# A change to a kernel

A Trainium2 kernel in raw Bass. Each change is traced through the code before it is run; then its result is given, and at the end why.

## The inputs

From the reference program:

~~~python
kernel_name = 'mk_decoder_postln_d1_seqx_r4_445c36'
~~~

The reference program's inputs, by name, type and shape:

~~~text
x: float32 [4, 512, 512]
ctx_1024: float32 [4, 512, 256]
L0_attn_log_decay: float32 [16]
L0_attn_Wq: float32 [512, 512]
L0_attn_Wk: float32 [512, 512]
L0_attn_Wv: float32 [512, 512]
L0_attn_Wo: float32 [512, 512]
L0_attn_Wg1: float32 [512, 32]
L0_attn_Wg2: float32 [32, 512]
L0_attn_norm_w: float32 [512]
L0_xattn_Wq: float32 [128, 256]
L0_xattn_bq: float32 [128]
L0_xattn_Wk: float32 [128, 256]
L0_xattn_bk: float32 [128]
L0_ffn_gate_w: float32 [512, 1536]
L0_ffn_up_w: float32 [512, 1536]
L0_ffn_down_w: float32 [1536, 512]
L0_ffn_gate_scale: float32 [1536]
L0_ffn_up_scale: float32 [1536]
L0_ffn_down_scale: float32 [512]
~~~

## The kernel

This version passes the check below. Parts that the changes do not touch are left out, as marked.

~~~python
from contextlib import ExitStack
import concourse.bass as bass
from concourse import mybir
F32 = mybir.dt.float32
F32R = mybir.dt.float32r
F16 = mybir.dt.float16
BF16 = mybir.dt.bfloat16
U32 = mybir.dt.uint32
I32 = mybir.dt.int32
ALU = mybir.AluOpType
ACT = mybir.ActivationFunctionType
AX_X = mybir.AxisListType.X
P = 128
B, N, D = 4, 512, 512
H, HD = 16, 32
C = N // P
K = D // P
G = K
# ... lines 19 to 27 left out
PA_USES = C + C + 2 * G
B5_USES = 1 + 3 * G
# ... lines 30 to 33 left out
def build(nc, x, ctx_in, ld, wq, wk, wv, wo, wg1, wg2, nw, xwq, xbq, xwk, xbk,
# ... lines 35 to 42 left out
    with ExitStack() as top:
# ... lines 44 to 56 left out
        with ExitStack() as ph:
# ... lines 58 to 60 left out
            for w in ("wq", "wk", "wv"):
# ... lines 62 to 81 left out
            state = s1("state", [P, C - 1, HD])
            state_d = s1("state_d", [P, HD])
            state_bd = s1("state_bd", [P, C - 1, J, HD])
            decay = s1("decay", [P, G, J, P])
            qdec = s1("qdec", [P, G, P])
            kdec = s1("kdec", [P, G, P])
            cdec = s1("cdec", [P, G, HD])
# ... lines 89 to 108 left out
            ldp = s1("ldp", [P, G])
            ldn = s1("ldn", [P, G])
            ld127 = s1("ld127", [P, G])
            nw_p = s1("nw_p", [P, K])
            wq_raw = wdn[:, 4:12, :].rearrange("p f d -> p (f d)").bitcast(F32).rearrange("p (k d) -> p k d", k=K)
            wk_raw = v[:]
# ... lines 115 to 122 left out
            wq_loaded, wk_loaded, wv_loaded, wo_loaded = (
                sem("wq_loaded"), sem("wk_loaded"), sem("wv_loaded"), sem("wo_loaded"))
# ... lines 125 to 129 left out
            wqk_hi_done, wqk_lo_done, wvo_hi_done, wg_hi_done, wlo_done = (
                sem("wqk_hi_done"), sem("wqk_lo_done"), sem("wvo_hi_done"), sem("wg_hi_done"), sem("wlo_done"))
# ... lines 132 to 134 left out
            y_loaded = [sem(f"y{i}_loaded") for i in range(2)]
            x1_stored = [sem(f"x1_{i}_stored") for i in range(2)]
            raw_loaded = [sem(f"raw{i}_loaded") for i in range(2)]
            magic_exp, magic_ready, raw_added, prep_done = (
                sem("magic_exp"), sem("magic_ready"), sem("raw_added"), sem("prep_done"))
            pa_ps, pa_done, xth_done, tanh_done = sem("pa_ps"), sem("pa_done"), sem("xth_done"), sem("tanh_done")
            b5_ps, b5_done, g1h_done = sem("b5_ps"), sem("b5_done"), sem("g1h_done")
            qhi_done, q_split, khi_done, k_split = sem("qhi_done"), sem("q_split"), sem("khi_done"), sem("k_split")
            kd_ready, qd_ready = sem("kd_ready"), sem("qd_ready")
            sc_ps, probs_done, pv_done, og_done = sem("sc_ps"), sem("probs_done"), sem("pv_done"), sem("og_done")
            state_step, state_ready = sem("state_step"), sem("state_ready")
            sq_ready, ss_ready = sem("sq_ready"), sem("ss_ready")
            ss_scaled, rs_ready, ogn_ready = sem("ss_scaled"), sem("rs_ready"), sem("ogn_ready")
            ot_ps, oth_done, ot_done, wo_ps, y_done = (
                sem("ot_ps"), sem("oth_done"), sem("ot_done"), sem("wo_ps"), sem("y_done"))
# ... lines 150 to 157 stand in the diff
                return PA_USES * b + n + 1
            def pa_read(b, n):
                return 2 + PA_USES * b + n + 1
            G1, KN, ST, GA = 0, 1, 2, 3
            def b5_result(b, n):
                return B5_USES * b + n + 1
            def b5_free(b, n):
                return B5_USES * b + n + 1
            def b5_read(b, n):
                return 1 + B5_USES * b + n + 1
            def heads(b, nb):
# ... lines 169 to 198 stand in the diff
                return st
# ... lines 200 to 209 stand in the diff
                    ("X", "at", 2, 3), ("X", "squares"), ("X", "x1t", 0, 1), ("turned", b, 0), ("X", "x1t", 2, 3), ("out", b, 0),
                    ("turned", b, 1), ("X", "xm", 0), ("out", b, 1), ("turned", b, 2), ("X", "xm", 1), ("out", b, 2),
# ... lines 212 to 218 stand in the diff
                with eng.Fori(0, B - 1) as i:
                    for st in heads(i, i + 1) + outputs_and_values(i, i + 1):
                        stage(*st)
                for st in last_batch():
                    if st[0] == "X":
                        x_stage(0, st[1:])
                    else:
                        stage(*st)
                pipeline(eng, x_stage, inner_tile, down_tile)
            def run_loads(sp, stage, first_loads, loop):
# ... lines 229 to 235 stand in the diff
                with sp.Fori(0, B - 1) as i:
                    for st in heads(i, i + 1) + outputs_and_values(i, i + 1):
                        stage(*st)
                for st in last_batch():
                    if st[0] == "X":
                        x_stage(0, st[1:])
                    else:
                        stage(*st)
                loop()
        with ExitStack() as ph:
            def s2(name, shape, dt=F32):
                return sb(name, shape, dt, ph)
            xw_raw = s2("xw_raw", [P, 2, CTX])
            cn = s2("cn", [P, C, CTX])
            xw_hi = s2("xw_hi", [P, 2, KC, P], F32R)
# ... lines 251 to 329 left out
            def sync_phase2(sp):
                def first_loads():
                    sp.wait_ge(pa_ps, PA_USES * (B + 1))
                    sp.dma_start(xw_raw[:, 0, :], xwq).then_inc(xw_loaded, 16)
                    sp.dma_start(xw_raw[:, 1, :], xwk).then_inc(xw_loaded, 16)
                    sp.dma_start(cn[:], ctx_t[0]).then_inc(cn_loaded, 16)
                    for s in x1_stored:
                        sp.wait_ge(s, 16 + 32)
                    for t in range(C):
                        sp.dma_start(x1n[:, t, :], x1_dram[t]).then_inc(x1_loaded[t], 16)
                    sp.dma_start(xb[:, 0:1], xbq.rearrange("(p a) -> p a", a=1)).then_inc(xb_loaded, 16)
                    sp.dma_start(xb[:, 1:2], xbk.rearrange("(p a) -> p a", a=1)).then_inc(xb_loaded, 16)
                    sp.dma_start(gs[:], gate_s.rearrange("(f p) -> p f", p=P), allow_slow_non_contiguous=True).then_inc(sc_loaded, 16)
                    sp.dma_start(us[:], up_s.rearrange("(f p) -> p f", p=P), allow_slow_non_contiguous=True).then_inc(sc_loaded, 16)
                def store(i, t):
                    sp.wait_ge(out_ready, i * C + t + 1)
                    sp.dma_start(out_t[i * C + t], y3[:, t, :]).then_inc(out_stored[t], 16)
                def loop():
                    sp.wait_ge(x1_ready, B * C)
                    sp.dma_start(down_b[:], down_s.rearrange("(a n) -> a n", a=1).to_broadcast([P, D])
                                 ).then_inc(down_loaded, 16)
                    for s in x1_stored:
                        sp.wait_ge(s, 16 + 16 * B * C // 2)
                    with sp.Fori(0, B - 1) as i:
                        sp.wait_ge(xp_ps, xp_result(i, CT + KC - 1))
                        sp.dma_start(cn[:], ctx_t[i + 1]).then_inc(cn_loaded, 16)
                        for t in range(C):
                            sp.wait_ge(xp_done, xp_read(i, XM + t))
                            sp.dma_start(x1n[:, t, :], x1_dram[(i + 1) * C + t]).then_inc(x1_loaded[t], 16)
# ... lines 359 to 362 left out
                    for t in range(C):
                        sp.wait_ge(out_stored[t], 16 * (B + 1))
                return first_loads, loop
            def gpsimd_phase2(pool):
# ... lines 367 to 373 left out
                def x_stage(b, st):
                    if st[0] == "weights":
                        pool.sem_inc(flo_done, 2)
# ... lines 377 to 380 left out
                    elif st[0] == "squares":
                        pool.wait_ge(og_done, 1 + B * G)
# ... lines 383 to 405 left out
            def scalar_phase2(act):
# ... lines 407 to 411 left out
                def x_stage(b, st):
# ... lines 413 to 418 left out
                    elif st[0] == "squares":
                        act.wait_ge(og_done, 1 + B * G)
# ... lines 421 to 466 left out
            def tensor_phase2(pe):
                def column_norms():
                    pe.wait_ge(const2, 3)
                    pe.wait_ge(og_done, 1 + B * G)
# ... lines 471 to 483 left out
                def three(out_, a_hi, a_lo, b_hi, b_lo, ks):
                    for k in ks:
                        for q, (a, bb) in enumerate(((a_hi, b_hi), (a_hi, b_lo), (a_lo, b_hi))):
# ... lines 487 to 495 left out
                def x_stage(b, st):
                    if st[0] == "weights":
                        pe.wait_ge(xw_loaded, 32)
                        pe.wait_ge(pa_done, 2 + PA_USES * B)
# ... lines 500 to 546 left out
                def inner_tile(i, f):
# ... lines 548 to 550 left out
                    for w, (first_bank, ready) in enumerate(((0, g_ps), (2, u_ps))):
                        for k in range(K):
                            for q, xt in enumerate((x2t_hi, x2t_lo)):
# ... lines 554 to 556 left out
                def down_tile(i, t):
# ... lines 558 to 561 left out
                    for f in range(FT):
                        for q, fa in enumerate((fu_hi, fu_lo)):
# ... lines 564 to 567 left out
            def vector_phase2(dve):
# ... lines 569 to 583 left out
                def finish_scales():
# ... lines 585 to 589 left out
                    dve.sem_inc(back_done, 1)
# ... lines 591 to 613 left out
                def x_stage(b, st):
                    if st[0] == "weights":
                        dve.sem_inc(xp_done, 2)
                        dve.sem_inc(gu_done, 2)
                        dve.sem_inc(dn_done, 2)
                        for t in range(C):
                            dve.sem_inc(out_stored[t], 16)
# ... lines 621 to 635 left out
                    elif st[0] == "squares":
                        dve.wait_ge(og_done, 1 + B * G)
# ... lines 638 to 713 left out
                    if t >= 1:
                        stats3(i, t - 1)
                    if t >= 2:
                        norm3(i, t - 2)
                    if t == C - 1:
                        stats3(i, t)
                        norm3(i, t - 1)
                        norm3(i, t)
                return x_stage, inner_tile, down_tile
        with nc.Block() as block:
            @block.sync
            def _(sp):
                sp.dma_start(ldb[:], ld.rearrange("(a h) -> a h", a=1).to_broadcast([P, H])
                             ).then_inc(ld_loaded, 16)
                for j in range(J):
# ... lines 729 to 735 stand in the diff
                    n = b * PREP + r
                    if r < 6:
                        src = (gate_t, up_t)[r // 3][b, :, (r % 3) * 512:(r % 3 + 1) * 512]
                    else:
                        src = down_t[b * 3 + (r - 6)]
                    sp.wait_ge(prep_done, n + 1 if r == 0 else n)
                    sp.dma_start(raw[:, r % 2, :], src).then_inc(raw_loaded[r % 2], 16)
                def load_y(b, c):
                    sp.wait_ge(x1_stored[c % 2], 32 * b + 16 * (c // 2) + 16)
                    sp.dma_start(y[:, c % 2, :], x_t[b * C + c]).then_inc(y_loaded[c % 2], 16)
                def store_x1(b, c):
                    sp.wait_ge(x1_ready, b * C + c + 1)
                    sp.dma_start(x1_dram[b * C + c], y[:, c % 2, :]).then_inc(x1_stored[c % 2], 16)
                def stage(name, b, *a):
                    if name == "x":
                        t = a[0]
                        if isinstance(b, int) and t < 2:
                            load_x(b, t)
                        if t >= 2:
                            sp.wait_ge(pa_ps, pa_result(b, t - 2))
                            load_x(b, t)
                        if isinstance(b, int) and t == 3:
# ... lines 758 to 764 stand in the diff
                        elif a[0] == PREP - 1 and not isinstance(b, int):
                            load_raw(b + 1, 0)
                            load_raw(b + 1, 1)
                    elif name == "scores" and a == (0, 1):
                        if not isinstance(b, int):
                            for t in range(2):
                                sp.wait_ge(pa_ps, pa_result(b, t + 2))
                                load_x(b + 1, t)
                    elif name == "scores" and a == (G - 1, 0):
                        sp.wait_ge(wlo_done, K + 3)
                        load_y(b, 0)
                        load_y(b, 1)
                    elif name == "out" and a[0] >= 1:
                        store_x1(b, a[0] - 1)
                        if a[0] + 1 < C:
                            load_y(b, a[0] + 1)
                    elif name == "end":
                        store_x1(b, C - 1)
                run_loads(sp, stage, *sync_phase2(sp))
            @block.gpsimd
            def _(pool):
                nc.gpsimd.memset(ident[:], 0.0).then_inc(ident_zero, 1)
                nc.gpsimd.iota(diff_i, pattern=[[1, P]], base=0, channel_multiplier=-1).then_inc(iota_done, 1)
                nc.gpsimd.iota(ramp_i, pattern=[[1, P]], base=0, channel_multiplier=0).then_inc(iota_done, 1)
                pool.wait_ge(ident_zero, 1)
                nc.gpsimd.affine_select(out=ident[:], in_=ident[:], compare_op=ALU.not_equal, fill=1.0,
                                        base=0, pattern=[[-1, P]], channel_multiplier=1).then_inc(const_done, 1)
                pool.sem_inc(prep_done, 1)
                nc.gpsimd.memset(neg_half[:], -0.5)
                nc.gpsimd.memset(eps_tile[:], EPS)
                nc.gpsimd.memset(eps_group[:], EPS * GROUP_SCALE)
                nc.gpsimd.memset(blocks_of_4[:], 1.0).then_inc(blocks_step, 1)
                pool.wait_ge(blocks_step, 1)
                nc.gpsimd.affine_select(out=blocks_of_4[:], in_=blocks_of_4[:], compare_op=ALU.is_ge, fill=0.0,
                                        base=0, pattern=[[-HD, J], [0, HD]], channel_multiplier=1
                                        ).then_inc(blocks_step, 1)
                pool.wait_ge(blocks_step, 2)
                nc.gpsimd.affine_select(out=blocks_of_4[:], in_=blocks_of_4[:], compare_op=ALU.is_ge, fill=0.0,
                                        base=HD - 1, pattern=[[HD, J], [0, HD]], channel_multiplier=-1
                                        ).then_inc(blocks_step, 1)
                for h in range(H):
                    pool.wait_ge(masks_exp, h + 1)
                    dh = decay[:, h // J, h % J, :]
                    nc.gpsimd.affine_select(out=dh, in_=dh, compare_op=ALU.is_ge,
                                            fill=0.0, base=0, pattern=[[1, P]], channel_multiplier=-1
                                            ).then_inc(masks_done, 1)
                for k in range(K):
# ... lines 812 to 823 left out
                    pool.wait_ge(wvo_hi_done, K + k + 1)
                    nc.gpsimd.tensor_tensor(w_lo["wo"][:, k, :], wo_raw[:, k, :], f32v(w_hi["wo"][:, k, :]),
                                            ALU.subtract).then_inc(wlo_done, 1)
                pool.wait_ge(tables_done, 1)
                def stage(name, b, *a):
                    if name == "prep":
                        r = a[0]
                        pool.wait_ge(magic_ready, b * PREP + r + 1)
                        piece = raw[:, r % 2, :]
                        nc.gpsimd.tensor_tensor(piece, piece, magic[:], ALU.add).then_inc(raw_added, 1)
                        pool.wait_ge(raw_added, b * PREP + r + 1)
                        if r < 6:
                            dst = wgu[:, r // 3, b, (r % 3) * 512:(r % 3 + 1) * 512]
                        else:
                            dst = wdn[:, b * 3 + (r - 6), :]
# ... lines 839 to 849 stand in the diff
                        else:
                            pool.wait_ge(pa_done, pa_read(b, V0 + C - 1))
                        nc.gpsimd.tensor_tensor(
                            qd[:], qf[:, P:N].rearrange("p (c s) -> p c s", c=C - 1),
                            qdec[:, g, :].unsqueeze(1).to_broadcast([P, C - 1, P]), ALU.mult).then_inc(qd_ready, 1)
                    elif name == "norm":
                        g = a[0]
                        n = b * G + g + 1
                        pool.wait_ge(ss_ready, n)
                        nc.gpsimd.tensor_tensor(ss_e[:], ss[:], eps_group[:], ALU.add).then_inc(ss_scaled, 1)
                        pool.wait_ge(ss_scaled, n)
                        nc.gpsimd.tensor_tensor(rs[:], ss_e[:], neg_half[:], ALU.pow).then_inc(rs_ready, 1)
                        pool.wait_ge(rs_ready, n)
                        o4 = og[:, :, g * P:(g + 1) * P].rearrange("p c (j e) -> p c j e", j=J)
                        rs4 = rs[:].rearrange("p (c j) -> p c j", c=C).unsqueeze(3).to_broadcast([P, C, J, HD])
                        nc.gpsimd.tensor_tensor(o4, o4, rs4, ALU.mult).then_inc(ogn_ready, 1)
                    elif name == "out":
                        n = b * C + a[0] + 1
                        pool.wait_ge(mv_ready, n)
                        nc.gpsimd.tensor_tensor(var_e[:], mv[:, 1:2], eps_tile[:], ALU.add
                                                ).then_inc(var_ready, 1)
                        pool.wait_ge(var_ready, n)
                        nc.gpsimd.tensor_tensor(rstd[:], var_e[:], neg_half[:, 0:1], ALU.pow
                                                ).then_inc(rstd_ready, 1)
                run(pool, stage, *gpsimd_phase2(pool))
            @block.scalar
            def _(act):
                act.dma_start(wv_raw, wv.rearrange("(k p) n -> p k n", p=P)).then_inc(wv_loaded, 16)
                act.dma_start(nw_p[:], nw.rearrange("(k p) -> p k", p=P), allow_slow_non_contiguous=True
# ... lines 879 to 890 left out
                for g in range(G):
                    nc.scalar.activation(qdec[:, g, :], ramp, ACT.Exp, scale=ldp[:, g:g + 1],
                                         bias=ldp[:, g:g + 1])
                    mm = nc.scalar.activation(kdec[:, g, :], ramp, ACT.Exp, scale=ldn[:, g:g + 1],
                                              bias=ld127[:, g:g + 1])
                mm.then_inc(tables_done, 1)
                for w, w_raw, loaded, count in (("wv", wv_raw, wv_loaded, 16), ("wo", wo_raw, wo_scaled, K)):
                    act.wait_ge(loaded, count)
                    for k in range(K):
                        nc.scalar.activation(w_hi[w][:, k, :], w_raw[:, k, :], ACT.Copy).then_inc(wvo_hi_done, 1)
                def stage(name, b, *a):
                    if name == "x":
                        t = a[0]
                        act.wait_ge(pa_ps, pa_result(b, t))
                        nc.scalar.activation(xt_hi[:, :, t * P:(t + 1) * P],
# ... lines 906 to 912 stand in the diff
                        if name == "q" and (a[0] > 0 or not isinstance(b, int)):
                            act.wait_ge(q_split, m - 1)
                            act.wait_ge(qd_ready, m - 1)
                        if name == "k" and (a[0] > 0 or not isinstance(b, int)):
                            act.wait_ge(k_split, m - 1)
                            act.wait_ge(kd_ready, m - 1)
                        nc.scalar.activation(dst, bank[n % 2][:], ACT.Tanh, scale=0.5).then_inc(tanh_done, 1)
                        if name == "q":
                            act.wait_ge(pa_done, pa_read(b, n))
                            if a[0] == 0 and isinstance(b, int):
                                act.wait_ge(qb_zero, 2)
                            for j in range(J):
                                r = slice(j * HD, (j + 1) * HD)
                                mm = nc.scalar.activation(qb_hi[r, :, j % 2, :],
                                                          qf[r, :].rearrange("p (c s) -> p c s", c=C), ACT.Copy)
                                mm.then_inc(qhi_done, 1)
                        elif name == "k":
                            act.wait_ge(pa_done, pa_read(b, n))
# ... lines 931 to 934 left out
                    elif name == "gated":
                        n = b * G + a[0] + 1
# ... lines 937 to 939 left out
                    elif name == "k_turned":
# ... lines 941 to 944 left out
                    elif name == "gate":
                        n = 3 * a[0] + GA
                        act.wait_ge(b5_ps, b5_result(b, n))
                        act.wait_ge(og_done, b * G + a[0] + 1)
# ... lines 949 to 956 left out
            def _(pe):
                pe.sem_inc(pa_ps, PA_USES)
                def values_wait(b, g, c):
                    if c == 0:
                        pe.wait_ge(og_done, b * G + g + 1)
                    pe.wait_ge(probs_done, 2 + b * 16 + g * 4 + 2 * (c // 2) + 2)
                    if c == 1:
                        pe.wait_ge(qd_ready, b * G + g + 1)
                        pe.wait_ge(state_ready, b * G + g + 1)
# ... lines 966 to 971 left out
                                          v[:, c, cols], start=(c + j == 0), stop=(c == C - 1 and j == J - 1),
                                          skip_group_check=True)
                    if j == J - 1:
                        mm.then_inc(pv_done, 1)
                def stage(name, b, *a):
                    first_batch = isinstance(b, int) and b == 0
                    if name == "x":
                        t = a[0]
                        if first_batch and t == 0:
                            pe.wait_ge(const_done, 1)
                        pe.wait_ge(xin_loaded[t % 2], 32 * b + 16 * (t // 2 + 1))
                        pe.wait_ge(pa_done, pa_free(b, t))
                        for k in range(K):
                            mm = nc.tensor.transpose(bank[t % 2][:, k * P:(k + 1) * P],
                                                     xin[:, t % 2, k * P:(k + 1) * P], ident[:])
# ... lines 987 to 997 stand in the diff
                            values_wait(*between)
                        for k in range(K):
                            for i, (wt, xt) in enumerate(((w_hi, xt_hi), (w_hi, xt_lo), (w_lo, xt_hi))):
                                mm = nc.tensor.matmul(bank[n % 2][:], wt["w" + name][:, k, g * P:(g + 1) * P],
                                                      xt[:, k, :], start=(k + i == 0), stop=(k == K - 1 and i == 2))
                            if k == K - 1:
                                mm.then_inc(pa_ps, 1)
                            if between:
                                value(*between, k)
                    elif name == "v":
                        t = a[0]
                        n = V0 + t
                        if first_batch and t == 0:
                            pe.wait_ge(wlo_done, K)
                        pe.wait_ge(pa_done, pa_free(b, n))
                        for k in range(K):
                            for i, (xt, wt) in enumerate(((xt_hi, w_hi), (xt_hi, w_lo), (xt_lo, w_hi))):
# ... lines 1015 to 1017 left out
                    elif name == "g1":
# ... lines 1019 to 1021 left out
                        for k in range(K):
                            for i, (wt, xt) in enumerate(((wg1_hi, xt_hi), (wg1_hi, xt_lo), (wg1_lo, xt_hi))):
# ... lines 1024 to 1026 left out
                    elif name == "scores":
                        g, w = a
                        if w == 0:
                            pe.wait_ge(q_split, b * G + g + 1)
                            pe.wait_ge(k_split, b * G + g + 1)
                        pe.wait_ge(probs_done, b * 16 + g * 4 + w * 2 + 2)
                        for c2 in range(2):
                            ch = slice((2 * w + c2) * P, (2 * w + c2 + 1) * P)
                            for i, (kt, qb) in enumerate(((kt_hi, qb_hi), (kt_hi, qb_lo), (kt_lo, qb_hi))):
                                for p in range(2):
                                    r = slice(p * 2 * HD, (p + 1) * 2 * HD)
                                    mm = nc.tensor.matmul(bank[2 + p][:, c2 * 2 * P:(c2 + 1) * 2 * P], kt[r, ch],
                                                          qb[r, 2 * w + c2, :, :], start=(i == 0), stop=(i == 2))
                                    if c2 == 1 and i == 2:
                                        mm.then_inc(sc_ps, 1)
                    elif name == "values":
                        g, c = a
                        values_wait(b, g, c)
                        for j in range(J):
                            value(b, g, c, j)
                    elif name == "k_turned":
                        g = a[0]
                        pe.wait_ge(kd_ready, b * G + g + 1)
                        pe.wait_ge(b5_done, b5_free(b, 3 * g + KN))
                        for c in range(C - 1):
                            mm = nc.tensor.transpose(bank[5][:, c * P:(c + 1) * P], kd[:, c, :], ident[:])
                        mm.then_inc(b5_ps, 1)
                    elif name == "state":
                        g = a[0]
                        pe.wait_ge(b5_done, b5_read(b, 3 * g + KN))
                        for c in range(C - 1):
                            for j in range(J):
                                cols = slice((g * J + j) * HD, (g * J + j + 1) * HD)
                                mm = nc.tensor.matmul(bank[5][j * HD:(j + 1) * HD, c * HD:(c + 1) * HD],
                                                      kn[:, c, j * HD:(j + 1) * HD], v[:, c, cols],
                                                      start=True, stop=True)
                        mm.then_inc(b5_ps, 1)
                    elif name == "gate":
                        g = a[0]
                        pe.wait_ge(b5_done, b5_free(b, 3 * g + GA))
                        for c in range(C):
                            mm = nc.tensor.matmul(bank[5][:, c * P:(c + 1) * P], g1_st[:, c * P:(c + 1) * P],
                                                  wg2_st[:, g * P:(g + 1) * P], start=True, stop=True)
                        mm.then_inc(b5_ps, 1)
                    elif name == "turned":
                        c = a[0]
                        pe.wait_ge(ogn_ready, b * G + G)
# ... lines 1074 to 1078 left out
                    elif name == "out":
# ... lines 1080 to 1084 left out
                        for k in range(K):
                            for i, (ot, wt) in enumerate(((ot_hi, w_hi), (ot_hi, w_lo), (ot_lo, w_hi))):
# ... lines 1087 to 1090 left out
            @block.vector
            def _(dve):
                dve.sem_inc(pa_done, 2)
                dve.sem_inc(b5_done, 1)
                dve.sem_inc(probs_done, 2)
                dve.sem_inc(og_done, 1)
                dve.sem_inc(ot_done, 1)
                dve.sem_inc(y_done, 1)
                dve.sem_inc(x1_stored[0], 16)
                dve.sem_inc(x1_stored[1], 16)
                dve.wait_ge(iota_done, 2)
                nc.vector.tensor_scalar(diff, diff_i, 0.0, None, ALU.max).then_inc(ramps_done, 1)
                nc.vector.tensor_copy(ramp, ramp_i).then_inc(ramps_done, 1)
                for qb in (qb_hi, qb_lo):
                    nc.vector.memset(f32v(qb[:]), 0.0).then_inc(qb_zero, 1)
# ... lines 1106 to 1112 stand in the diff
                    for k in range(K):
                        dve.wait_ge(wqk_hi_done, i * K + k + 1)
                        nc.vector.tensor_tensor(w_lo[w][:, k, :], w_raw[:, k, :], f32v(w_hi[w][:, k, :]),
                                                ALU.subtract).then_inc(wqk_lo_done, 1)
                dve.wait_ge(g1raw_loaded, 64)
                nc.vector.tensor_copy(wg1_hi[:], g1raw).then_inc(wg_hi_done, 1)
                dve.wait_ge(g2raw_loaded, 64)
                nc.vector.tensor_copy(wg2_st[:], g2raw).then_inc(wg_hi_done, 1)
                dve.wait_ge(small_loaded, 16)
                dve.wait_ge(wo_loaded, 16)
                for k in range(K):
                    nc.vector.tensor_scalar(wo_raw[:, k, :], wo_raw[:, k, :], nw_p[:, k:k + 1],
                                            GROUP_SCALE ** 0.5 / 16, ALU.mult, ALU.mult).then_inc(wo_scaled, 1)
                dve.wait_ge(tables_done, 1)
                nc.vector.tensor_copy(cdec[:], qdec[:, :, P - 1:P].to_broadcast([P, G, HD])).then_inc(tables_done, 1)
# ... lines 1128 to 1131 left out
                def stage(name, b, *a):
                    if name == "prep":
                        r = a[0]
                        n = b * PREP + r + 1
                        dve.wait_ge(prep_done, n)
                        dve.wait_ge(raw_loaded[r % 2], 16 * (b * (PREP // 2 + (r + 1) % 2) + r // 2 + 1))
                        nc.vector.tensor_scalar(magic[:].bitcast(U32), raw[:, r % 2, :].bitcast(U32), 0x7F800000, None,
                                                ALU.bitwise_and).then_inc(magic_exp, 1)
                        dve.wait_ge(magic_exp, n)
                        nc.vector.tensor_scalar(magic[:], magic[:], 2.0 ** -6, 1.5 * 2.0 ** 20, ALU.max, ALU.mult
                                                ).then_inc(magic_ready, 1)
                    elif name == "x":
                        t = a[0]
                        dve.wait_ge(xth_done, b * C + t + 1)
                        sl = (slice(None), slice(None), slice(t * P, (t + 1) * P))
# ... lines 1147 to 1153 stand in the diff
                        nc.vector.scalar_tensor_tensor(out=dst, in0=dst, scalar=1.0, in1=bank[n % 2][:],
                                                       op0=ALU.add, op1=ALU.mult).then_inc(pa_done, 1)
                        if name == "q":
                            for j in range(J):
                                r = slice(j * HD, (j + 1) * HD)
                                dve.wait_ge(qhi_done, (m - 1) * J + j + 1)
                                mm = nc.vector.tensor_tensor(qb_lo[r, :, j % 2, :],
                                                             qf[r, :].rearrange("p (c s) -> p c s", c=C),
                                                             f32v(qb_hi[r, :, j % 2, :]), ALU.subtract)
                            mm.then_inc(q_split, 1)
                        elif name == "k":
                            dve.wait_ge(khi_done, m)
                            nc.vector.tensor_tensor(kt_lo[:], kf[:], f32v(kt_hi[:]), ALU.subtract
                                                    ).then_inc(k_split, 1)
                    elif name == "g1":
# ... lines 1169 to 1174 left out
                    elif name == "scores":
# ... lines 1176 to 1188 left out
                    elif name == "state":
                        g = a[0]
                        n = (b * G + g) * 5
                        dve.wait_ge(b5_ps, b5_result(b, 3 * g + ST))
                        nc.vector.tensor_copy(state[:, 0, :], bank[5][:, 0:HD]).then_inc(state_step, 1)
                        for c in range(1, C - 1):
                            dve.wait_ge(state_step, n + 2 * c - 1)
                            nc.vector.tensor_tensor(state_d[:], state[:, c - 1, :], cdec[:, g, :], ALU.mult
                                                    ).then_inc(state_step, 1)
                            dve.wait_ge(state_step, n + 2 * c)
                            mm = nc.vector.tensor_tensor(state[:, c, :], bank[5][:, c * HD:(c + 1) * HD],
                                                         state_d[:], ALU.add)
                            mm.then_inc(state_step, 1)
                        dve.wait_ge(state_step, n + 5)
                        dve.sem_inc(b5_done, 1)
                        nc.vector.tensor_tensor(
                            state_bd[:], state[:].unsqueeze(2).to_broadcast([P, C - 1, J, HD]),
                            blocks_of_4[:].unsqueeze(1).to_broadcast([P, C - 1, J, HD]), ALU.mult
                            ).then_inc(state_ready, 1)
                    elif name == "gated":
                        g = a[0]
                        dve.wait_ge(b5_done, b5_read(b, 3 * g + GA))
                        dve.wait_ge(pv_done, b * 16 + 4 * g + 4)
                        nc.vector.scalar_tensor_tensor(out=og[:, :, g * P:(g + 1) * P], in0=gt[:], scalar=1.0,
                                                       in1=bank[4][:].rearrange("p (c d) -> p c d", c=C),
                                                       op0=ALU.add, op1=ALU.mult).then_inc(og_done, 1)
                    elif name == "norm":
                        g = a[0]
                        dve.wait_ge(sq_ready, b * G + g + 1)
                        nc.vector.tensor_reduce(ss[:], osq[:].rearrange("p c (j e) -> p (c j) e", j=J), AX_X,
                                                ALU.add).then_inc(ss_ready, 1)
                    elif name == "turned":
                        c = a[0]
                        dve.wait_ge(oth_done, b * C + c + 1)
                        nc.vector.tensor_tensor(ot_lo[:], bank[6][:].rearrange("p (k c) -> p k c", k=K),
                                                f32v(ot_hi[:]), ALU.subtract).then_inc(ot_done, 1)
                    elif name == "out":
                        c = a[0]
                        n = b * C + c + 1
                        if c >= 1:
                            x1(b, c - 1)
                        dve.wait_ge(wo_ps, n)
                        dve.wait_ge(y_loaded[c % 2], 32 * b + 16 * (c // 2 + 1))
                        nc.vector.tensor_tensor(y[:, c % 2, :], bank[7][:], y[:, c % 2, :], ALU.add
                                                ).then_inc(y_done, 1)
                        dve.wait_ge(y_done, 1 + n)
                        nc.vector.bn_stats(bst[:], y[:, c % 2, :])
# ... lines 1236 to 1244 left out
def kernel(**inputs):
# ... lines 1246 to 1251 left out
    for name in _INS:
        a = _np.ascontiguousarray(inputs[name])
        arrays[f"in_{name}_dram"] = a
        args.append(nc.dram_tensor(f"in_{name}_dram", a.shape, _mybir.dt.from_np(a.dtype), kind="ExternalInput").ap())
    args.append(nc.dram_tensor("out_0_dram", (B, N, D), _mybir.dt.float32, kind="ExternalOutput").ap())
# ... lines 1257 to 1259 left out
~~~

## The check

Each version is built for the chip and then run in the instruction-level simulator with its race detector on. The run must end, and the outputs must be finite and agree with the reference within bounds. A version can fail by a data race, a semaphore race, a deadlock, NaN or inf, wrong values, a read of memory that it has not written, or a refusal by the build. The simulator fills memory that was never written with NaN and refuses most reads of bytes that still belong to an earlier tile. The race detector takes semaphore waits and drains, with what follows from them, as order. Queue order serves between TensorE's matmuls and transposes, except in the row-tile case below; on another engine it does not order a compute instruction's write after an earlier compute instruction's read, whatever the distance. It also counts as data races, when nothing orders them, two engines on one PSUM bank and 32-partition quadrant, reads included; two matmuls from different row tiles of one tiling mode into one bank and quadrant; and two Pool instructions in which different Q7 cores both read or both write the same 16 partitions, the cores being counted from each operand's start partition. A wait on an engine's compute instruction covers its earlier compute instructions. Most reads of SBUF or PSUM bytes last written under another tensor's name are refused, padding included.

## Change 1, to the kernel above

~~~diff
--- before.py
+++ after.py
@@ -150,8 +150,10 @@
             mv_ready, var_ready, rstd_ready, x1_ready = (
                 sem("mv_ready"), sem("var_ready"), sem("rstd_ready"), sem("x1_ready"))
             V0 = C + 2
-            def qn(g):
-                return C if g == 0 else V0 + C + 2 * (g - 1)
+            def pa_use(name, i):
+                if name == "v":
+                    return V0 + i
+                return (C if i == 0 else V0 + C + 2 * (i - 1)) + (name == "q")
             def pa_result(b, n):
                 return PA_USES * (b + 1) + n + 1
             def pa_free(b, n):
@@ -169,30 +171,26 @@
                 st = []
                 for g in range(G):
                     if g >= 1:
-                        st += [("scores", b, g, 0), ("values", b, g - 1, 3), ("gated", b, g - 1), ("prep", b, 2 * g)]
-                        st.append(("k_turned", b, g))
-                    st += [("scores", b, g, 1), ("state", b, g)]
+                        st += [("scores", b, g, 0), ("state", b, g)]
+                    st += [("prep", b, 2 * g + 1), ("scores", b, g, 1)]
                     if g >= 1:
                         st.append(("norm", b, g - 1))
-                    st.append(("prep", b, 2 * g + 1))
                     if g < G - 1:
-                        st += [("q", b, g + 1, (b, g, 0)), ("k", b, g + 1, None), ("values", b, g, 1),
-                               ("gate", b, g), ("values", b, g, 2)]
+                        st += [("k", b, g + 1, None), ("prep", b, 2 * g + 2), ("q", b, g + 1, (b, g, 0)),
+                               ("values", b, g, 1), ("gate", b, g), ("values", b, g, 2),
+                               ("k_turned", b, g + 1), ("values", b, g, 3), ("gated", b, g)]
                     elif nb is not None:
                         st += [("x", nb, 0), ("x", nb, 1), ("values", b, g, 0), ("x", nb, 2), ("x", nb, 3),
-                               ("gate", b, g), ("q", nb, 0, (b, g, 1)), ("prep", b, 2 * g + 2),
-                               ("k", nb, 0, (b, g, 2)), ("values", b, g, 3)]
-                    else:
-                        st += [("values", b, g, 0), ("values", b, g, 1), ("prep", b, 2 * g + 2), ("gate", b, g),
-                               ("values", b, g, 2), ("values", b, g, 3)]
-                return st + [("gated", b, G - 1)]
+                               ("gate", b, g), ("k", nb, 0, (b, g, 1)), ("prep", b, 2 * g + 2),
+                               ("q", nb, 0, (b, g, 2)), ("values", b, g, 3), ("gated", b, g)]
+                return st
             def outputs_and_values(b, nb):
                 outs = [] if b is None else [
                     [], [("turned", b, 0)], [("out", b, 0), ("turned", b, 1)],
                     [("out", b, 1), ("turned", b, 2)], [("out", b, 2), ("turned", b, 3)], [("out", b, 3), ("end", b)]]
                 ins = [] if nb is None else [
                     [("g1", nb)], [("v", nb, 0), ("prep", nb, 0), ("v", nb, 1)], [("v", nb, 2)], [("v", nb, 3)],
-                    [("scores", nb, 0, 0)], [("k_turned", nb, 0)]]
+                    [("k_turned", nb, 0), ("scores", nb, 0, 0)], [("state", nb, 0)]]
                 st = [] if b is None else [("norm", b, G - 1)]
                 for i in range(6):
                     st += (ins[i] if ins else []) + (outs[i] if outs else [])
@@ -200,10 +198,8 @@
             def last_batch():
                 b, g = B - 1, G - 1
                 st = heads(b, None)
-                cut = st.index(("prep", b, 2 * g + 1)) + 1
-                loads = st.index(("k", b, g, None)) + 1
-                st = st[:loads] + [("X", "loads")] + st[loads:cut]
-                return st + [
+                loads = st.index(("q", b, g, (b, g - 1, 0))) + 1
+                return st[:loads] + [("X", "loads")] + st[loads:] + [
                     ("X", "weights"), ("values", b, g, 0), ("X", "ctx"), ("values", b, g, 1), ("gate", b, g),
                     ("X", "qk"), ("values", b, g, 2), ("prep", b, 2 * g + 2), ("values", b, g, 3),
                     ("X", "en", 0, 1), ("gated", b, g), ("norm", b, g), ("X", "en", 2, 3), ("X", "at", 0, 1),
@@ -212,7 +208,7 @@
                     ("turned", b, 3), ("X", "xm", 2), ("out", b, 3), ("end", b), ("X", "norms"), ("X", "xm", 3),
                     ("X", "x2t", 0, 1), ("X", "scales"), ("X", "x2t", 2, 3)]
             def run(eng, stage, x_stage, inner_tile, down_tile):
-                for st in [("x", 0, t) for t in range(C)] + [("q", 0, 0, None), ("k", 0, 0, None)]:
+                for st in [("x", 0, t) for t in range(C)] + [("k", 0, 0, None), ("q", 0, 0, None)]:
                     stage(*st)
                 for st in outputs_and_values(None, 0):
                     stage(*st)
@@ -229,7 +225,7 @@
                 def x_stage(b, st):
                     if st[0] == "loads":
                         first_loads()
-                for st in [("x", 0, t) for t in range(C)] + [("q", 0, 0, None), ("k", 0, 0, None)]:
+                for st in [("x", 0, t) for t in range(C)] + [("k", 0, 0, None), ("q", 0, 0, None)]:
                     stage(*st)
                 for st in outputs_and_values(None, 0):
                     stage(*st)
@@ -729,7 +725,7 @@
                     sp.dma_start(ldp[j * HD:(j + 1) * HD, :],
                                  ld.rearrange("(g j) -> j g", j=J)[j:j + 1, :].to_broadcast([HD, G]),
                                  allow_slow_non_contiguous=True).then_inc(ld_loaded, 16)
-                sp.dma_start(wq_raw, wq.rearrange("(k p) n -> p k n", p=P)).then_inc(wq_loaded, 16)
+                sp.dma_start(wk_raw, wk.rearrange("(k p) n -> p k n", p=P)).then_inc(wk_loaded, 16)
                 def load_x(b, t):
                     sp.dma_start(xin[:, t % 2, :], x_t[b * C + t]).then_inc(xin_loaded[t % 2], 16)
                 def load_raw(b, r):
@@ -758,7 +754,7 @@
                             load_raw(b, 0)
                             load_raw(b, 1)
                         if isinstance(b, int) and t == 1:
-                            sp.dma_start(wk_raw, wk.rearrange("(k p) n -> p k n", p=P)).then_inc(wk_loaded, 16)
+                            sp.dma_start(wq_raw, wq.rearrange("(k p) n -> p k n", p=P)).then_inc(wq_loaded, 16)
                     elif name == "prep":
                         if a[0] + 2 < PREP:
                             load_raw(b, a[0] + 2)
@@ -839,11 +835,11 @@
                         nc.gpsimd.tensor_tensor(dst, piece, magic[:], ALU.subtract).then_inc(prep_done, 1)
                     elif name == "k":
                         g = a[0]
-                        pool.wait_ge(pa_done, pa_read(b, qn(g) + 1))
+                        pool.wait_ge(pa_done, pa_read(b, pa_use("k", g)))
                         nc.gpsimd.tensor_tensor(
                             kd[:], kf[:, 0:(C - 1) * P].rearrange("p (c s) -> p c s", c=C - 1),
                             kdec[:, g, :].unsqueeze(1).to_broadcast([P, C - 1, P]), ALU.mult).then_inc(kd_ready, 1)
-                    elif name == "k_turned":
+                    elif name == "state":
                         g = a[0]
                         if g >= 1:
                             pool.wait_ge(pv_done, b * 16 + 4 * g)
@@ -906,7 +902,7 @@
                                              bank[t % 2][:].rearrange("p (k c) -> p k c", k=K), ACT.Copy
                                              ).then_inc(xth_done, 1)
                     elif name in ("q", "k", "v"):
-                        n = {"q": qn(a[0]), "k": qn(a[0]) + 1, "v": V0 + a[0]}[name]
+                        n = pa_use(name, a[0])
                         m = b * G + a[0] + 1
                         dst = {"q": qf[:], "k": kf[:], "v": v[:, a[0], :]}[name]
                         act.wait_ge(pa_ps, pa_result(b, n))
@@ -987,11 +983,11 @@
                         mm.then_inc(pa_ps, 1)
                     elif name in ("q", "k"):
                         g = a[0]
-                        n = qn(g) + (name == "k")
-                        if name == "q" and g == 0:
+                        n = pa_use(name, g)
+                        if name == "k" and g == 0:
                             pe.wait_ge(pa_done, pa_read(b, C - 1))
                         if first_batch and g == 0:
-                            pe.wait_ge(wqk_lo_done, K if name == "q" else 2 * K)
+                            pe.wait_ge(wqk_lo_done, K if name == "k" else 2 * K)
                         pe.wait_ge(pa_done, pa_free(b, n))
                         between = a[1]
                         if between:
@@ -1106,7 +1102,7 @@
                 dve.wait_ge(ld_loaded, 16 * (1 + J))
                 nc.vector.tensor_scalar(ldn[:], ldp[:], -1.0, None, ALU.mult).then_inc(ldn_done, 1)
                 nc.vector.tensor_scalar(ld127[:], ldp[:], float(P - 1), None, ALU.mult).then_inc(ldn_done, 1)
-                for i, (w, w_raw, loaded) in enumerate((("wq", wq_raw, wq_loaded), ("wk", wk_raw, wk_loaded))):
+                for i, (w, w_raw, loaded) in enumerate((("wk", wk_raw, wk_loaded), ("wq", wq_raw, wq_loaded))):
                     dve.wait_ge(loaded, 16)
                     for k in range(K):
                         nc.vector.tensor_copy(w_hi[w][:, k, :], w_raw[:, k, :]).then_inc(wqk_hi_done, 1)
@@ -1147,7 +1143,7 @@
                         nc.vector.tensor_tensor(xt_lo[sl], bank[t % 2][:].rearrange("p (k c) -> p k c", k=K),
                                                 f32v(xt_hi[sl]), ALU.subtract).then_inc(pa_done, 1)
                     elif name in ("q", "k", "v"):
-                        n = {"q": qn(a[0]), "k": qn(a[0]) + 1, "v": V0 + a[0]}[name]
+                        n = pa_use(name, a[0])
                         m = b * G + a[0] + 1
                         dst = {"q": qf[:], "k": kf[:], "v": v[:, a[0], :]}[name]
                         dve.wait_ge(tanh_done, b * 12 + n - C + 1)
~~~

### Trace

1. The hunks in order.
   - `qn` becomes `pa_use`; k takes the earlier PA slot and q the later (banks `n % 2`, `pa_ps`, `pa_done`).
   - `heads`: k before q, `k_turned` of g+1 before `values(g,3)`, `state(g)` right after `scores(g,0)`, preps moved.
   - `outputs_and_values`: `ins[4]` is now `k_turned, scores(0,0)`, and `ins[5]` is `state(nb,0)`.
   - `last_batch`: new cut for "loads".
   - `run` and `run_loads` prologues: k then q.
   - sync: `wk_raw` is loaded first, `wq_raw` at x stage t=1.
   - Pool: the kd wait uses `pa_use("k", g)`; the qd stage is renamed from `k_turned` to `state`.
   - ACT, PE and DVE: slots from `pa_use`; PE first-use waits swapped (`wqk_lo_done`); DVE weight split order swapped (w_hi, w_lo).

2. Slot numbering. C=4, V0=6: x 0..3, k0=4, q0=5, v 6..9, k1=10, q1=11, k2=12, q2=13, k3=14, q3=15. The total is 16 and `PA_USES = C + C + 2 * G` is 16. The issue order in prologue and loop is x, k0, q0, v, k1, q1 and so on, so counts rise with the slots. The bank parity alternates as before.

3. Weights. Does any weight wait now name the wrong half? DVE splits wk first, so `wqk_lo_done` K means wk is split. PE waits K for k and 2K for q. The sources are still `wk_raw` (aliasing v) and `wq_raw` (in wdn). ACT's first write of v follows `pa_ps` of v0, whose matmul follows the PE wait of 2K on `wqk_lo_done`. That covers every DVE read of `wk_raw`. Closed.

4. Prep order. r=0 in `outputs_and_values`; g=0 gives 1, 2; g=1 gives 3, 4; g=2 gives 5, 6; g=3 gives 7 and then 8. For the last batch `heads` ends with 7 and `last_batch` adds 8. The sequence is monotone, so `raw` and `prep_done` counts hold.

5. Pool's qd at `state`, g>=1. Is qf of g complete, now that q comes after k? Pool waits `pv_done >= b*16 + 4*g`, so `values(g-1,3)` on PE is finished. PE issued `k_turned(g)` before it, with `b5_done >= b5_free(b, 3g+1) = 13b+3g+2`, which includes the reading of GA(g-1). ACT handles `gate(g-1)` after `q(g)`, where it ran `act.wait_ge(pa_done, pa_read(b, n))`. The increment itself is in left-out lines, but DVE's `gated` waits for it through `b5_read` and increments nothing for it in its printed lines. On that reading qf is finished before qd. The same `pv_done` wait covers the earlier readers of qd.

6. qd at g=0: Pool waits `pa_read(b, V0+C-1)`, a DVE increment of v3 that follows q0 on DVE's queue. It also follows `gated(b-1,3)`, which waited on `pv_done`. Closed.

7. kd and kn reuse. Pool overwrites kd for g+1 after `pa_done` of k(g+1). That matmul was issued after `k_turned(g)` on PE, and the skill page on TensorE says matmuls complete in program order. kn is rewritten after the `b5_ps` of the next turn, later than the previous `state`. Bank 5 uses run GA(g-1), KN(g), ST(g), GA(g), matching 3g, 3g+1, 3g+2, 3g+3. Closed.

8. `state(0,0)` and its operand v. The PE stage reads `v[:, c, cols]` for `c in range(C - 1)`, so c = 0, 1, 2. DVE finishes each v tile in place by `scalar_tensor_tensor(out=dst, in0=dst, ... in1=bank[n % 2])`, incrementing `pa_done`. Which PE wait shows that v2 is finished? The only wait in the stage is `pe.wait_ge(b5_done, b5_read(b, 3 * g + KN))`, that is `b5_done >= 3`.

9. Prologue, b=0, with `outputs_and_values(None, 0)`: there are no `outs`. PE's order is k0, q0, g1, v0, v1, v2, v3, `k_turned(0,0)`, `scores(0,0)`, `state(0,0)`.
   - v3 is use 9 and waits `pa_free = 10`. The seed is 2, so uses 0..7 are done: v1 is in, v2 (use 8, count 11) is not.
   - `k_turned` waits `kd_ready >= 1`, from Pool after k0 only, and `b5_done >= 2`, which is the G1 reading issued before the v stages.
   - `scores(0,0)` waits `q_split >= 1`, `k_split >= 1` and `probs_done >= 2`. The first two come from DVE before v0; the last is the seed `dve.sem_inc(probs_done, 2)`.
   - `b5_done >= 3` adds the KN reading, an ACT stage placed after ACT's v3 tanh. ACT's tanh on v3 waits for `pa_ps` and its printed v branch waits on no `pa_done`. The body of ACT's `k_turned` is left out; its work is on bank 5 and kn.
   None of the printed waits reaches `pa_done` 11.

10. What ordered this earlier? Formerly `state(0)` stood after `scores(0,1)`, whose PE wait is `probs_done >= 0+0+2+2 = 4`. That needs DVE's handling of `scores(0,0)`, which lies behind v3 on DVE's queue. Moving `state(0,0)` ahead of `scores(0,1)` drops that wait. Pool's qd wait on v3 stands on Pool's queue, and PE meets `qd_ready` only at `values(0,1)`, later.

11. Could a later trip save it? For b>=1, `out(b,2)` sits between `scores(nb,0,0)` and `state(nb,0)`. Its PE waits (left out) on ot would follow DVE's `turned(b,2)`, itself after v3. The prologue has no such stage, so the exposure is in the first batch. For g>=1 all of v was already covered by `probs_done` waits.

12. Progress. DVE handles `scores(0,0)` before `state(0)`, matching PE. ACT's `q(g+1)` waits `qd_ready` of g, which Pool issues before prep 2g+2, and PE reaches `values(g,1)` after the q matmuls. DVE's `state(nb,0)` follows `gated(b,3)`, so `state_bd` is free. No cycle is seen.

13. Weighing: numbering, weights, preps, kd and qd hold, and no cycle appears. The one fault found is in the prologue: PE's `state(0,0)` reads `v[:, 2, :]` with nothing ordering it after DVE's in-place write of that tile. v0 and v1 are covered, v2 is not. The bytes were written already by ACT's tanh, so this is not a never-written read. The race detector should report the DVE write against the TensorE read on any schedule, ahead of any value comparison. The remaining doubt is a wait inside ACT's unprinted `k_turned` lines.

Verdict before the run: it fails with a data race (chance of passing: 10 in 100).

### Result

The version failed with a data race.

~~~text
RaceCondition: Single-core race (core 0)
READ(v) without proper synchronization with prior op WRITE(v) which is DVE instruction #47, but this READ is only synchronized with DVE instructions through #46.
Prior Instruction I-4229 : DVE TensorScalarPtr wait:S[tanh_done]>=5 out=[dt.float32@v_set+1024:[[2048, 128], [1, 512]]] in=[dt.float32@v_set+1024:[[2048, 128], [1, 512]], 1, dt.float32@bank0_set:[[512, 128], [1, 512]]] op0=AluOpType.add reverse0=False op1=AluOpType.mult reverse1=False apply_transpose=False is_tensor_scalar_addr=False is_scalar_tensor_tensor=True is_tensor_tensor_scan=False negate_second_output=False  update:S[pa_done]++1
Current Instruction I-1814 :  PE Matmult out=[dt.float32@bank5_set+64:[[512, 32], [1, 32]]] in=[dt.float32@v_set+1024:[[2048, 128], [1, 32]], dt.float32@kn_set+256:[[384, 128], [1, 32]]] start_tensor_calc=True stop_tensor_calc=True tile_size=(128, 32) tile_position=(0, 0) 
~~~

## Trying a fix

Steps 8 to 10 found this fault. DVE #47 waits `tanh_done` 5, the v2 tile after k0, q0, v0 and v1; `v_set+1024` is `v[:, 2, :]`, read at c=2 by `state(0,0)`. PE is synchronized only through #46 and needs `pa_done` 11.

~~~diff
--- before.py
+++ after.py
@@ -1051,4 +1051,6 @@
                         g = a[0]
                         pe.wait_ge(b5_done, b5_read(b, 3 * g + KN))
+                        if g == 0:
+                            pe.wait_ge(pa_done, pa_read(b, V0 + C - 2))
                         for c in range(C - 1):
                             for j in range(J):
~~~

`pa_read(0, V0 + C - 2)` is 2 + 8 + 1 = 11, the increment of DVE's in-place write of v2, and it covers v0 and v1. Later groups keep their `probs_done` cover. DVE reaches that increment before its own `scores(0,0)` and `state(0,0)`, so no cycle is added, and no count changes. The remaining risk is a second fault in the reordered stages, notably in left-out lines or in phase 2 buffers. Chance of passing: 85 in 100.

The patched version failed with a data race.

~~~text
RaceCondition: Single-core race (core 0)
WRITE(ss) without proper synchronization with prior op READ(ss) which is Pool instruction #73, but this WRITE is only synchronized with Pool instructions through #72.
Prior Instruction I-633 :  PL TensorTensor wait:S[ss_ready]>=R[Pool_tmp_630] out=[dt.float32@ss_e_set:[[16, 128], [1, 16]]] in=[dt.float32@ss_set:[[16, 128], [1, 16]], dt.float32@eps_group_set:[[16, 128], [1, 16]]] op=AluOpType.add  update:S[ss_scaled]++1
Current Instruction I-4660 : DVE TensorReduce wait:S[sq_ready]>=R[DVE_tmp_4497] out=[dt.float32@ss_set:[[16, 128], [1, 16]]] in=[dt.float32@osq_set:[[512, 128], [32, 16], [1, 32]]] op=AluOpType.add axis=AxisListType.X  update:S[ss_ready]++1
~~~

### A second try, on top of the first

The v race is gone; a second fault that it hid now shows. DVE I-4660, the `tensor_reduce` of `norm`, overwrites `ss` synchronized only through Pool #72, while Pool #73, I-633, reads `ss`. Formerly `norm(g-1)` stood before prep 2g+1. The change put that prep first. At g=3 Pool now runs prep 7, `norm(2)`, prep 8, and DVE's prep 8 waits only for `prep_done` after prep 7, so nothing carries `norm(2)` to DVE's `norm(3)`. Earlier pairs stay covered: prep 2g+2 follows `norm(g-1)` on Pool, and DVE's prep 2g+3 waits for it before `norm(g)`. `rs` has the same gap, as Pool's last multiply of `norm(2)` reads it. Waiting on `ogn_ready` at b*G+g before DVE's write covers both, `rs` through `ss_ready`; waiting on `ss_scaled` would cover only `ss`.

~~~diff
--- before.py
+++ after.py
@@ -1213,4 +1213,6 @@
                     elif name == "norm":
                         g = a[0]
+                        if g >= 1:
+                            dve.wait_ge(ogn_ready, b * G + g)
                         dve.wait_ge(sq_ready, b * G + g + 1)
                         nc.vector.tensor_reduce(ss[:], osq[:].rearrange("p c (j e) -> p (c j) e", j=J), AX_X,
~~~

`ogn_ready` rises once per group, so b*G+g names the end of Pool's previous norm, which needs only an earlier DVE `ss_ready`; no cycle follows. The next increment comes after `ss_ready`, hence after the new wait. Group 0 stays covered: DVE's prep 1 waits for Pool's prep 0, which follows the last norm. The same gap in the last batch closes too. Phase 2 buffers and left-out lines remain the risk. Chance of passing: 82 in 100.

The patched version passed the check.

The run confirms that the two waits leave the check nothing to report; a chip run was not made. Both races are cured, with more order than needed: DVE's `norm` also waits for Pool's power and multiply. "`rs` has the same gap" is false: Pool's own `raw_added` wait at prep 8, and `ss_scaled` in `norm`, cover that earlier multiply. That extra order arises only at group 3, since at groups 1 and 2 the `prep_done` wait already covered the whole of Pool's previous norm.

## Why change 1 failed

Two rules decide the case, both from the check. Engines are ordered by waits and what follows from them, so a PE read of v needs a wait that reaches that tile's last DVE write. Before the change `state(0,0)` stood behind `scores(0,1)`, whose `probs_done` >= 4 needed DVE's work on `scores(0,0)`, queued behind v3; the DVE lines that raise `probs_done` there are left out, so this is read from the seed and the counts. The v2 increment that the repair waits for is the seed of 2 plus uses 0 to 8.

The second fault is a write after a read on another engine. A buffer that another engine reads may be rewritten only after a wait that covers that reader. `ss` had no such wait of its own: DVE's `prep_done` wait at prep 8 covered Pool's `norm(2)` while that stood before prep 7.

The Trainium skill's architecture page calls unsynchronized access to one memory a real hazard, so a chip could multiply a half-finished v2 or normalize with the next group's sums; neither was run on a chip, and timing might often hide both.

The trace in hindsight. Steps 8 to 10 hold and decided the first failure. Step 13 finds one fault only, and no step checks DVE's rewrite of `ss` against Pool's earlier read; step 4 checks the moved preps for their counts, not for the order that other stages took from them. The second run exposed that gap. Step 9 left ACT's unprinted `k_turned` body open; the first result settles that it gives no order covering v2. Step 11 rests on left-out `out` waits and step 5 partly on a left-out ACT increment; the patched version's pass reports no race at step 5's `qf`, without showing which left-out line supplies the order. It does not test step 11, because the added wait on v2 stands at group 0 of every batch. Step 12's "No cycle is seen" agrees with that pass, in which the run ended.

To carry over. When a stage moves past another stage on the same engine, list the waits it used to inherit from that stage, and the waits that other stages inherited from it. Check each operand's last writer, and each rewritten buffer's last readers, against the remaining waits (a reader on the writer's own engine too, unless both are TensorE instructions that queue order serves), especially in the prologue, where seeded counts and absent stages give less order, and in the last group of a loop, where the stage order differs.
